# A change to a kernel

A Trainium2 kernel in raw Bass. Each change is traced through the code before it is run; then its result is given, and at the end why.

## The inputs

From the reference program:

~~~python
kernel_name = 'mk_adj_resnorm_d1_adj_r2_b74223'
_drawn_inputs = setup_inputs
def setup_inputs(seed: int=0):
    np.random.seed(seed)
    _w = jnp.asarray
    def _rec_inputs():
        import jax
        import jax.numpy as jnp
        _gk = jax.random.key(seed)
        x = -0.000125 + 0.9999 * jax.random.normal(jax.random.fold_in(_gk, 1), (16, 512, 512), jnp.float32)
        _a = jax.random.bernoulli(jax.random.fold_in(_gk, 2), 0.0078125, (16, 512, 512))
        _a = jnp.logical_or(_a, jnp.swapaxes(_a, -1, -2))
        _a = jnp.logical_or(_a, jnp.eye(512, dtype=bool))
        _af = _a.astype(jnp.float32)
        _af = _af * jax.random.uniform(jax.random.fold_in(_gk, 3), (16, 512, 512), jnp.float32, 0.05, 0.999994)
        adj = _af
        return (x, adj)
    x, adj = _rec_inputs()
    def _L0_gnn_setup():
        import jax, jax.numpy as jnp
        import numpy as np
        B, N, H, E = (64, 256, 512, 4)
        BN_EPS = 1e-05
        key = jax.random.key(seed)
        ks = jax.random.split(key, 6)
        x = jax.random.normal(ks[0], (B, N, H), dtype=jnp.float32)
        adj = jax.random.uniform(ks[1], (B, N, N), dtype=jnp.float32)
        stdv = 1.0 / np.sqrt(H)
        expert_w = jax.random.uniform(ks[2], (E, H, H), minval=-stdv, maxval=stdv, dtype=jnp.float32)
        r_std = 1.0 / np.sqrt(H)
        router_w = jax.random.uniform(ks[3], (H, E), minval=-r_std, maxval=r_std, dtype=jnp.float32)
        router_b = jax.random.uniform(ks[4], (E,), minval=-r_std, maxval=r_std, dtype=jnp.float32)
        bn_gamma = jnp.ones((E, H), dtype=jnp.float32)
        bn_beta = jnp.zeros((E, H), dtype=jnp.float32)
        return {'x': x, 'adj': adj, 'router_w': router_w, 'router_b': router_b, 'expert_w': expert_w, 'bn_gamma': bn_gamma, 'bn_beta': bn_beta}
    _L0_gnn_all = _L0_gnn_setup()
    _L0_gnn_in = {k: v for k, v in _L0_gnn_all.items() if k in ('router_w', 'router_b', 'expert_w', 'bn_gamma', 'bn_beta')}
    del _L0_gnn_all
    return {'x': x, 'adj': adj, 'L0_gnn_router_w': _L0_gnn_in['router_w'], 'L0_gnn_router_b': _L0_gnn_in['router_b'], 'L0_gnn_expert_w': _L0_gnn_in['expert_w'], 'L0_gnn_bn_gamma': _L0_gnn_in['bn_gamma'], 'L0_gnn_bn_beta': _L0_gnn_in['bn_beta']}
def setup_inputs(seed=0):
    import zlib
    import numpy as np
    out = dict(_drawn_inputs(seed))
    spreads = {'L0_gnn_bn_gamma': (1.0, 0.2), 'L0_gnn_bn_beta': (0.0, 0.1)}
    factors = {}
    for name, (base, spread) in spreads.items():
        noise = np.random.default_rng([zlib.crc32(name.encode()), seed]).standard_normal(out[name].shape)
        drawn = base * np.exp(spread * noise) if base else spread * noise
        out[name] = jnp.asarray(drawn.astype(out[name].dtype))
    for name, factor in factors.items():
        out[name] = (out[name] * factor).astype(out[name].dtype)
    return out
~~~

## The kernel

This version passes the check below. Lines that stand in the diff are not repeated here, as marked.

~~~python
from contextlib import ExitStack
import concourse.bass as bass
from concourse import mybir
P = 128
F32 = mybir.dt.float32
F32R = mybir.dt.float32r
I32 = mybir.dt.int32
ALU = mybir.AluOpType
ACT = mybir.ActivationFunctionType
AX_X = mybir.AxisListType.X
def build(nc, x, adj_t, w, router_wt, router_b, gamma, beta, out):
    B, N, H = x.shape
    E = w.shape[0]
    C = H // P
    SLOT = C * N
    LOADS = 4
    X0, OUT0, T0 = 0, 6, 6 + B
    SLOTS = T0 + 2
    BN_EPS = LN_EPS = 1e-5
    assert N == H == C * P
    x_by4 = x.rearrange("b (p c) h -> b p (c h)", c=C)
    adj_by4 = adj_t.rearrange("b (p c) n -> b p (c n)", c=C)
    w_v = w.rearrange("e (c p) k -> e p c k", p=P)
    x_rows = x.rearrange("b (c p) h -> b p c h", p=P)
    out_rows = out.rearrange("b (c p) h -> b p c h", p=P)
    with ExitStack() as ctx:
        def sb(name, shape, dt=F32):
            return ctx.enter_context(nc.sbuf_tensor(name, shape, dt))
        def sem(name):
            return ctx.enter_context(nc.semaphore(name))
        arena = sb("arena", [P, SLOTS * SLOT])
        base = nc.lookup_mloc("arena").addr
        def split_part(name, slot):
            return nc.alloc_sbuf_tensor_at(name, [P, C, N], F32R, offset=base + slot * SLOT * 4)
        xhi, xlo = split_part("xhi", 0), split_part("xlo", 1)
# ... lines 36 to 46 stand in the diff
        xsum = sb("xsum", [P, H])
        junk = sb("junk", [P, H])
        racc = sb("router_partial", [P, E])
        ones = sb("ones", [P, P])
        ident = sb("ident", [P, P])
        scores = sb("scores", [P, E])
        best = sb("best", [P, 1])
        rank = sb("rank", [P, E])
        high = sb("high", [P, 1])
        down = sb("down", [P, E])
        top1 = sb("top1", [P, B], I32)
        top1f = sb("top1f", [P, B])
        iota = sb("iota", [P, E])
        mask = sb("mask", [P, E, B])
        cnt = sb("cnt", [P, E])
        rcnt = sb("rcnt", [P, E])
        st6 = sb("bn_parts", [P, C, 6])
        half_sq = sb("half_sq", [P, C, 2])
        half_sum = sb("half_sum", [P, C, 2])
        mv = sb("sums_of_batch", [P, B, 2, C])
        tot = sb("expert_sums", [P, E, 2, C])
        avg = sb("expert_means", [P, E, 2, C])
        var = sb("expert_var", [P, E, C])
        std = sb("expert_std", [P, E, C])
# ... lines 71 to 87 stand in the diff
        xhi_done, ahi_done, whi_done, thi_done = sem("xhi_done"), sem("ahi_done"), sem("whi_done"), sem("thi_done")
        xlo_done, alo_done, wlo_done, tlo_done = sem("xlo_done"), sem("alo_done"), sem("wlo_done"), sem("tlo_done")
        xsum_step, xsum_done, racc_done = sem("xsum_step"), sem("xsum_done"), sem("racc_done")
        scores_done, scores_read = sem("scores_done"), sem("scores_read")
        best_done, rank_done, high_done, top1_done = sem("best_done"), sem("rank_done"), sem("high_done"), sem("top1_done")
        t_full = sem("t_full")
        t_used = sem("t_used")
        o_full = sem("o_full")
        o_kept = sem("o_kept")
        bn_done, half_step, mv_done = sem("bn_done"), sem("half_step"), sem("mv_done")
        coef_step = sem("coef_step")
        var_done, std_done = sem("var_done"), sem("std_done")
        coef_done = sem("coef_done")
        loaded_row = [sem(f"loaded_row{q}") for q in range(LOADS)]
        aff_v, aff_a = sem("aff_v"), sem("aff_a")
# ... lines 103 to 140 stand in the diff
                    j = j0 + q
# ... lines 142 to 192 stand in the diff
                    act.wait_ge(t_used, (C - 1) * (i - 1) + c + 1)
                elif not first:
                    act.wait_ge(o_full, C * i)
                nc.scalar.activation(thi[:, c, :], t_bank[c][:, :], ACT.Copy).then_inc(thi_done, 1)
            def keep(i):
                for c in range(C):
                    act.wait_ge(o_full, C * i + c + 1)
                    nc.scalar.activation(slot(OUT0 + i, c), o_bank[c][:, :], ACT.Copy).then_inc(o_kept, 1)
            def step(i, keeps=True, w=True, following=True, first=False):
                if keeps:
                    keep(i - 2)
                if w:
                    w_hi(i - 1, first=isinstance(i, int) and i == 1)
                if following:
                    x_hi(i + 1)
                t_hi(i, 0, first)
                if following:
# ... lines 210 to 224 stand in the diff
            def affine(j, q, first=False):
                if not first:
                    act.wait_ge(turned, C * (j - 1))
                for c in range(AFF_DVE, C):
# ... lines 229 to 234 stand in the diff
                    nc.scalar.activation(squares[c], slot(X0 + j, c), ACT.Square, bias=nm[q][:, c:c + 1],
                                         accum_out=ssq[q][:, c:c + 1]).then_inc(sq_done, 1)
                act.wait_ge(sq_done, C * (j + 1))
                if not (isinstance(j, int) and j < 2):
                    act.wait_ge(rs_done, j - 1)
                nc.scalar.activation(sd[q][:, :], ssq[q][:, :], ACT.Sqrt, bias=eps[:, 0:1],
                                     scale=1.0 / H).then_inc(sd_done, 1)
            act.wait_ge(coef_done, 1)
            affine(0, 0, first=True)
# ... lines 244 to 257 stand in the diff
            nc.vector.memset(eps[:, :], BN_EPS).then_inc(const_set, 1)
# ... lines 259 to 275 stand in the diff
                                        ALU.subtract).then_inc(tlo_done, 1)
            def route(i, first=False):
                if first:
                    dve.wait_ge(loaded_const, 64)
                else:
                    dve.wait_ge(scores_done, i)
                dve.wait_ge(xsum_done, i + 1)
                for e in range(E):
                    if e or not first:
# ... lines 285 to 297 stand in the diff
                dve.wait_ge(best_done, i + 1)
                nc.vector.scalar_tensor_tensor(rank[:, :], scores[:, :], best[:, 0:1], down[:, :], ALU.is_ge,
                                               ALU.mult).then_inc(rank_done, 1)
                dve.wait_ge(rank_done, i + 1)
                nc.vector.tensor_reduce(high[:, :], rank[:, :], AX_X, ALU.max).then_inc(high_done, 1)
                dve.wait_ge(high_done, i + 1)
                nc.vector.tensor_scalar(top1[:, bass.ds(i, 1)], high[:, :], -1.0, float(E), ALU.mult,
                                        ALU.add).then_inc(top1_done, 1)
            def bn(i, first=False):
                for c in range(C):
                    dve.wait_ge(o_kept, C * i + c + 1)
                    if not first and not c:
                        dve.wait_ge(mv_done, 2 * i)
                    nc.vector.bn_stats(st6[:, c, :], slot(OUT0 + i, c)).then_inc(bn_done, 1)
                m, v = (st6[:, :, :].rearrange("p c (h s) -> p c h s", h=2)[:, :, :, t] for t in (1, 2))
                dve.wait_ge(bn_done, C * (i + 1))
                nc.vector.tensor_tensor(half_sq[:, :, :], m, m, ALU.mult).then_inc(half_step, 1)
                nc.vector.tensor_tensor(mv[:, bass.ds(i, 1), 0].rearrange("p b c -> p (b c)"), m[:, :, 0], m[:, :, 1],
                                        ALU.add).then_inc(mv_done, 1)
                dve.wait_ge(half_step, 2 * i + 1)
                nc.vector.scalar_tensor_tensor(half_sum[:, :, :], half_sq[:, :, :], N / 2, v, ALU.mult,
                                               ALU.add).then_inc(half_step, 1)
# ... lines 320 to 331 stand in the diff
                if following:
                    a_lo(i + 1)
                t_lo(i, 1)
                t_lo(i, 2)
# ... lines 336 to 374 stand in the diff
            dve.wait_ge(std_done, 1)
            link(nc.vector.reciprocal(std[:, :, :], std[:, :, :]))
            link(nc.vector.tensor_tensor(ab[:, :, 0], std[:, :, :], gb[:, 0], ALU.mult))
            link(nc.vector.tensor_tensor(ab[:, :, 1], mean_e, ab[:, :, 0], ALU.mult))
            link(nc.vector.tensor_tensor(ab[:, :, 1], gb[:, 1], ab[:, :, 1], ALU.subtract))
            by_batch = prod.rearrange("p (s b e) -> p s b e", s=2 * C, b=B)
            link(nc.vector.tensor_tensor(
                by_batch,
                ab[:, :, :, :].rearrange("p e s c -> p (s c) e").unsqueeze(2).broadcast_to([P, 2 * C, B, E]),
                mask[:, :, :].rearrange("p e b -> p b e").unsqueeze(1).broadcast_to([P, 2 * C, B, E]), ALU.mult))
            nc.vector.tensor_reduce(abb[:, :, :, :].rearrange("p s c b -> p (s c) b"), by_batch, AX_X,
                                    ALU.add).then_inc(coef_done, 1)
            dve.wait_ge(coef_done, 1)
            def affine(j, q, first=False):
                if not first:
                    dve.wait_ge(turned, C * (j - 1))
                for c in range(AFF_DVE):
                    nc.vector.tensor_scalar(slot(T0 + q, c), slot(OUT0 + j, c), abb[:, 0, c, bass.ds(j, 1)],
                                            abb[:, 1, c, bass.ds(j, 1)], ALU.mult, ALU.add).then_inc(aff_v, 1)
            def rows(j, q, l):
                dve.wait_ge(loaded_row[l], (j - l) * (16 // LOADS) + 16)
                for c in range(C):
                    dve.wait_ge(turned, C * j + c + 1)
                    nc.vector.scalar_tensor_tensor(slot(X0 + j, c), bank[C * q + c][:, :], 0.0, slot(X0 + j, c), ALU.max,
# ... lines 399 to 411 stand in the diff
            affine(1, 1, first=True)
            rows(0, 0, 0)
            affine(2, 0)
            rows(1, 1, 1)
            final(0, 0)
            with dve.Fori(2, B - 5, 4) as j0:
                for u in range(4):
                    j, q = j0 + u, u % 2
                    affine(j + 1, 1 - q)
                    rows(j, q, (2 + u) % LOADS)
                    final(j - 1, 1 - q)
            affine(B - 1, 1)
            rows(B - 2, 0, (B - 2) % LOADS)
            final(B - 3, 1)
            rows(B - 1, 1, (B - 1) % LOADS)
            final(B - 2, 0)
            final(B - 1, 1)
        @block.tensor
        def _(pe):
            def product(dst, parts, start, stop):
                (shi, slo), (mhi, mlo) = parts
# ... lines 433 to 452 stand in the diff
                        mm = product(t_bank[h][:, :], ((xhi[:, m, cols], xlo[:, m, cols]), (ahi[:, m, :], alo[:, m, :])),
# ... lines 454 to 463 stand in the diff
                        mm = product(o_bank[k][:, :], ((whi[:, h, cols], wlo[:, h, cols]), (thi[:, h, :], tlo[:, h, :])),
                                     h == 0, h == C - 1)
                        if h == C - 1:
# ... lines 467 to 479 stand in the diff
                for n in range(C):
                    if not first:
                        pe.wait_ge(summed, C * (j - 2) + n + 1)
                    for k in range(C):
                        mm = nc.tensor.transpose(bank[C * q + n][:, k * P:(k + 1) * P],
                                                 arena[:, (T0 + q) * SLOT + k * N + n * P:][:, 0:P], ident[:, :])
                    mm.then_inc(turned, 1)
            pe.wait_ge(ident_set, 2)
            pe.wait_ge(o_kept, C * B)
            turn(0, 0, first=True)
            turn(1, 1, first=True)
            with pe.Fori(2, B - 1, 2) as j0:
                for q in range(2):
                    turn(j0 + q, q)
def kernel(x, adj, L0_gnn_router_w, L0_gnn_router_b, L0_gnn_expert_w, L0_gnn_bn_gamma, L0_gnn_bn_beta):
    import numpy as np
    import concourse.bacc as bacc
    from concourse import mybir as mb
    from concourse.bass_utils import run_bass_kernel_spmd
    E, H = L0_gnn_bn_gamma.shape
    layout = {
        "x": np.ascontiguousarray(x),
        "adj_t": np.ascontiguousarray(np.swapaxes(adj, 1, 2)),
        "w": np.ascontiguousarray(L0_gnn_expert_w),
        "router_wt": np.ascontiguousarray(np.transpose(L0_gnn_router_w)).reshape(-1),
        "router_b": np.ascontiguousarray(L0_gnn_router_b),
        "gamma": np.ascontiguousarray(np.transpose(np.reshape(L0_gnn_bn_gamma, (E, H // 128, 128)), (2, 0, 1))),
        "beta": np.ascontiguousarray(np.transpose(np.reshape(L0_gnn_bn_beta, (E, H // 128, 128)), (2, 0, 1))),
    }
    nc = bacc.Bacc("TRN2", target_bir_lowering=False, num_devices=1)
    aps = [nc.dram_tensor(f"{k}_dram", v.shape, mb.dt.float32, kind="ExternalInput").ap() for k, v in layout.items()]
    out = nc.dram_tensor("out_dram", layout["x"].shape, mb.dt.float32, kind="ExternalOutput").ap()
    build(nc, *aps, out)
    r = run_bass_kernel_spmd(nc, [{f"{k}_dram": v for k, v in layout.items()}], core_ids=[0])
    return r.results[0]["out_dram"]
~~~

## The check

Each version is built for the chip and then run in the instruction-level simulator with its race detector on. The run must end, and the outputs must be finite and agree with the reference within bounds. A version can fail by a data race, a semaphore race, a deadlock, NaN or inf, wrong values, a read of memory that it has not written, or a refusal by the build. The simulator fills memory that was never written with NaN and refuses most reads of bytes that still belong to an earlier tile.

## Change 1, to the kernel above

~~~diff
--- before.py
+++ after.py
@@ -36,11 +36,15 @@
         ahi, alo = split_part("ahi", 2), split_part("alo", 3)
         whi, wlo = split_part("whi", 4), split_part("wlo", 5)
         thi, tlo = split_part("thi", T0), split_part("tlo", T0 + 1)
+        xhi0, xlo0 = split_part("xhi0", OUT0), split_part("xlo0", OUT0 + 1)
+        ahi0, alo0 = split_part("ahi0", OUT0 + 2), split_part("alo0", OUT0 + 3)
+        whi_last, wlo_last = split_part("whi_last", 2), split_part("wlo_last", 3)
         def slot(s, c=None, n=1):
             if c is None:
                 return arena[:, bass.ds(s * SLOT, SLOT)]
             return arena[:, bass.ds(s * SLOT + c * N, n * N)]
-        x_stage, a_stage, w_stage = OUT0 + B - 2, OUT0 + B - 1, 5
+        by_chunk = arena[:, :].rearrange("p (s n) -> p s n", n=N)
+        x_stage, a_stage, w_stage, w_stage_last = OUT0 + B - 2, OUT0 + B - 1, 5, 3
         rw = sb("router_w_rows", [P, E, H])
         rb = sb("router_b_rows", [P, E])
         gb = sb("gamma_beta", [P, 2, E, C])
@@ -71,17 +75,18 @@
         ab = sb("scale_shift", [P, E, 2, C])
         abb = sb("scale_shift_of_batch", [P, 2, C, B])
         eps = sb("eps", [P, 1])
-        s1 = [sb(f"rowsum{q}", [P, C]) for q in range(2)]
-        nm = [sb(f"negmean{q}", [P, C]) for q in range(2)]
-        ssq = [sb(f"rowsq{q}", [P, C]) for q in range(2)]
-        sd = [sb(f"rowstd{q}", [P, C]) for q in range(2)]
-        rs = [sb(f"rowrstd{q}", [P, C]) for q in range(2)]
+        row_stats = sb("row_stats", [P, 6, 2, C])
+        s1, nm, ssq, sd, rs, nmr = ([row_stats[:, t, q] for q in range(2)] for t in range(6))
+        weight = xsum[:, 0:2 * E * B].rearrange("p (s e b) -> p s e b", s=2, e=E)
+        last_share = xsum[:, 2 * E * B:2 * E * (B + C)].rearrange("p (s e c) -> p s e c", s=2, e=E)
         prod = rw[:, 0, :]
         squares = [junk[:, :]] + [rw[:, e, :] for e in range(1, C)]
         bank = [ctx.enter_context(nc.psum_tensor(f"bank{i}", [P, 512], F32)) for i in range(8)]
         t_bank, o_bank = bank[:4], bank[4:]
         scores_ps = t_bank[C - 1]
         loaded_const = sem("loaded_const")
+        loaded_xc = [sem(f"loaded_x_chunk{c}") for c in range(C)]
+        loaded_ac = [sem(f"loaded_a_chunk{c}") for c in range(C)]
         loaded_x, loaded_a, loaded_w = sem("loaded_x"), sem("loaded_a"), sem("loaded_w")
         const_set = sem("const_set")
         ident_set = sem("ident_set")
@@ -103,38 +108,52 @@
         turned = sem("turned")
         summed = sem("summed")
         nm_done, sq_done, sd_done, rs_done = sem("nm_done"), sem("sq_done"), sem("sd_done"), sem("rs_done")
-        fin_done = sem("fin_done")
+        nmr_done = sem("nmr_done")
+        fin_done, fin_a = sem("fin_done"), sem("fin_a")
         stored = sem("stored")
         AFF_DVE = 2
         AFF_ACT = C - AFF_DVE
+        FIN_DVE = 3
+        FIN_ACT = C - FIN_DVE
         block = ctx.enter_context(nc.Block())
         @block.sync
         def _(sp):
-            def load_xa(i, first=False):
-                if not first:
-                    sp.wait_ge(xlo_done, i)
-                    sp.wait_ge(xsum_done, i)
+            def load_chunks(i):
+                for c in range(C):
+                    if i:
+                        sp.wait_ge(xlo_done, C * (i - 1) + c + 1)
+                        sp.wait_ge(xsum_done, i)
+                    sp.dma_start(slot(x_stage, c), x_by4[i, :, c * H:(c + 1) * H]).then_inc(loaded_xc[c], 16)
+                    if i:
+                        sp.wait_ge(alo_done, C * (i - 1) + c + 1)
+                    sp.dma_start(slot(a_stage, c), adj_by4[i, :, c * N:(c + 1) * N]).then_inc(loaded_ac[c], 16)
+            def load_xa(i):
+                sp.wait_ge(xlo_done, C * i)
+                sp.wait_ge(xsum_done, i)
                 sp.dma_start(slot(x_stage), x_by4[bass.ds(i, 1)].rearrange("b p f -> (b p) f")).then_inc(loaded_x, 16)
-                if not first:
-                    sp.wait_ge(alo_done, i)
+                sp.wait_ge(alo_done, C * i)
                 sp.dma_start(slot(a_stage), adj_by4[bass.ds(i, 1)].rearrange("b p f -> (b p) f")).then_inc(loaded_a, 16)
-            load_xa(0, first=True)
+            load_chunks(0)
             sp.dma_start(rw[:, :, :].rearrange("p e h -> p (e h)"), router_wt.partition_broadcast(P)).then_inc(loaded_const, 16)
             sp.dma_start(rb[:, :], router_b.partition_broadcast(P)).then_inc(loaded_const, 16)
             sp.dma_start(gb[:, 0], gamma).then_inc(loaded_const, 16)
             sp.dma_start(gb[:, 1], beta).then_inc(loaded_const, 16)
-            load_xa(1)
+            load_chunks(1)
             with sp.Fori(2, B) as i:
                 load_xa(i)
             def load_rows(j, q):
                 sp.dma_start(slot(X0 + j).rearrange("p (c h) -> p c h", c=C),
                              x_rows[bass.ds(j, 1)].rearrange("b p c h -> (b p) c h")).then_inc(loaded_row[q], 16)
             def store_rows(j):
-                sp.wait_ge(fin_done, C * (j + 1))
+                sp.wait_ge(fin_done, FIN_DVE * (j + 1))
+                sp.wait_ge(fin_a, FIN_ACT * (j + 1))
                 sp.dma_start(out_rows[bass.ds(j, 1)].rearrange("b p c h -> (b p) c h"),
                              slot(X0 + j).rearrange("p (c h) -> p c h", c=C)).then_inc(stored, 16)
             sp.wait_ge(t_full, C * B)
-            for j in range(LOADS):
+            for j in range(2):
+                load_rows(j, j)
+            sp.wait_ge(o_full, C * B)
+            for j in range(2, LOADS):
                 load_rows(j, j)
             with sp.Fori(0, B - 2 * LOADS + 1, LOADS) as j0:
                 for q in range(LOADS):
@@ -142,51 +161,77 @@
                     sp.wait_ge(summed, C * (j + 1))
                     load_rows(j + LOADS, q)
                     store_rows(j)
-            for j in range(B - LOADS, B):
+            for j in range(B - LOADS, B - 1):
                 store_rows(j)
-            sp.wait_ge(stored, 16 * B)
+            for h in range(2):
+                sp.wait_ge(fin_done, FIN_DVE * (B - 1) + (C // 2 if h == 0 else FIN_DVE))
+                if h:
+                    sp.wait_ge(fin_a, FIN_ACT * B)
+                cs = slice(h * C // 2, (h + 1) * C // 2)
+                sp.dma_start(out_rows[B - 1, :, cs, :],
+                             slot(X0 + B - 1).rearrange("p (c h) -> p c h", c=C)[:, cs, :]).then_inc(stored, 16)
+            sp.wait_ge(stored, 16 * (B + 1))
         @block.gpsimd
         def _(pool):
             nc.gpsimd.memset(ident[:, :], 0.0).then_inc(ident_set, 1)
             pool.wait_ge(ident_set, 1)
             nc.gpsimd.affine_select(out=ident[:, :], in_=ident[:, :], compare_op=ALU.not_equal, fill=1.0, base=0,
                                     pattern=[[-1, P]], channel_multiplier=1).then_inc(ident_set, 1)
-            def load_w(i, first=False):
+            def load_w(i, first=False, last=False):
                 pool.wait_ge(top1_done, i + 1)
-                if not first:
+                if last:
+                    pool.wait_ge(t_full, C * B)
+                elif not first:
                     pool.wait_ge(o_full, C * i)
                 e = pool.value_load(top1[0:1, bass.ds(i, 1)], min_val=0, max_val=E - 1)
-                pool.dma_start(slot(w_stage).rearrange("p (c k) -> p c k", c=C),
-                             w_v[bass.ds(e, 1)].rearrange("e p c k -> (e p) c k")).then_inc(loaded_w, 16)
-            def sum_x(i, first=False):
-                pool.wait_ge(loaded_x, 16 * (i + 1))
-                if not first:
+                pool.dma_start(slot(w_stage_last if last else w_stage).rearrange("p (c k) -> p c k", c=C),
+                               w_v[bass.ds(e, 1)].rearrange("e p c k -> (e p) c k")).then_inc(loaded_w, 16)
+            def sum_x(i, chunks=False):
+                if chunks:
+                    pool.wait_ge(loaded_xc[0], 16 * (i + 1))
+                    pool.wait_ge(loaded_xc[1], 16 * (i + 1))
+                else:
+                    pool.wait_ge(loaded_x, 16 * (i - 1))
+                if not (chunks and i == 0):
                     pool.wait_ge(racc_done, E * i)
                 nc.gpsimd.tensor_tensor(xsum[:, :], slot(x_stage, 0), slot(x_stage, 1), ALU.add).then_inc(xsum_step, 1)
                 for c in range(2, C):
+                    if chunks:
+                        pool.wait_ge(loaded_xc[c], 16 * (i + 1))
                     pool.wait_ge(xsum_step, (C - 2) * i + c - 1)
                     nc.gpsimd.tensor_tensor(xsum[:, :], xsum[:, :], slot(x_stage, c),
                                             ALU.add).then_inc(xsum_done if c == C - 1 else xsum_step, 1)
-            sum_x(0, first=True)
-            sum_x(1)
+            sum_x(0, chunks=True)
+            sum_x(1, chunks=True)
             load_w(0, first=True)
             with pool.Fori(1, B - 1) as i:
                 sum_x(i + 1)
                 load_w(i)
-            load_w(B - 1)
+            load_w(B - 1, last=True)
         @block.scalar
         def _(act):
-            def split_hi(dst, stage, loaded, used, used_at, done, i, first=False):
-                act.wait_ge(loaded, 16 * (i + 1))
-                if not first:
-                    act.wait_ge(used, used_at)
-                nc.scalar.activation(dst[:, :, :].rearrange("p c n -> p (c n)"), slot(stage), ACT.Copy).then_inc(done, 1)
-            def x_hi(i, first=False):
-                split_hi(xhi, x_stage, loaded_x, t_full, C * i, xhi_done, i, first)
-            def a_hi(i, first=False):
-                split_hi(ahi, a_stage, loaded_a, t_full, C * i, ahi_done, i, first)
-            def w_hi(i, first=False):
-                split_hi(whi, w_stage, loaded_w, o_full, C * i, whi_done, i, first)
+            def x_hi(i):
+                act.wait_ge(loaded_x, 16 * (i - 1))
+                act.wait_ge(t_full, C * i)
+                for c in range(C):
+                    nc.scalar.activation(xhi[:, c, :], slot(x_stage, c), ACT.Copy).then_inc(xhi_done, 1)
+            def a_hi(i):
+                act.wait_ge(loaded_a, 16 * (i - 1))
+                act.wait_ge(t_full, C * i)
+                for c in range(C):
+                    nc.scalar.activation(ahi[:, c, :], slot(a_stage, c), ACT.Copy).then_inc(ahi_done, 1)
+            def chunk_hi(i, c, x_part, a_part):
+                act.wait_ge(loaded_xc[c], 16 * (i + 1))
+                nc.scalar.activation(x_part[:, c, :], slot(x_stage, c), ACT.Copy).then_inc(xhi_done, 1)
+                act.wait_ge(loaded_ac[c], 16 * (i + 1))
+                nc.scalar.activation(a_part[:, c, :], slot(a_stage, c), ACT.Copy).then_inc(ahi_done, 1)
+            def w_hi(i, first=False, last=False):
+                act.wait_ge(loaded_w, 16 * (i + 1))
+                if not first and not last:
+                    act.wait_ge(o_full, C * i)
+                for c in range(C):
+                    nc.scalar.activation((whi_last if last else whi)[:, c, :], slot(w_stage_last if last else w_stage, c),
+                                         ACT.Copy).then_inc(whi_done, 1)
             def t_hi(i, c, first=False):
                 act.wait_ge(t_full, C * i + c + 1)
                 if not first and c < C - 1:
@@ -210,15 +255,21 @@
                     a_hi(i + 1)
                 for c in range(1, C):
                     t_hi(i, c, first)
-            x_hi(0, first=True)
-            a_hi(0, first=True)
-            step(0, keeps=False, w=False, first=True)
+            for c in range(C):
+                chunk_hi(0, c, xhi0, ahi0)
+            for c in range(C - 1):
+                chunk_hi(1, c, xhi, ahi)
+            t_hi(0, 0, first=True)
+            t_hi(0, 1, first=True)
+            chunk_hi(1, C - 1, xhi, ahi)
+            t_hi(0, 2, first=True)
+            t_hi(0, 3, first=True)
             step(1, keeps=False)
             with act.Fori(2, B - 1) as i:
                 step(i)
             step(B - 1, following=False)
             keep(B - 2)
-            w_hi(B - 1)
+            w_hi(B - 1, last=True)
             keep(B - 1)
             act.wait_ge(var_done, 1)
             nc.scalar.activation(std[:, :, :], var[:, :, :], ACT.Sqrt, bias=eps[:, 0:1]).then_inc(std_done, 1)
@@ -229,6 +280,12 @@
                     nc.scalar.activation(slot(T0 + q, c), slot(OUT0 + j, c), ACT.Identity,
                                          bias=abb[:, 1, c, bass.ds(j, 1)],
                                          scale=abb[:, 0, c, bass.ds(j, 1)]).then_inc(aff_a, 1)
+            def final(j, q):
+                act.wait_ge(nmr_done, j + 1)
+                for c in range(FIN_DVE, C):
+                    y = by_chunk[:, bass.ds((X0 + j) * C + c, 1), :].rearrange("p a n -> p (a n)")
+                    nc.scalar.activation(y, y, ACT.Identity, bias=nmr[q][:, c:c + 1],
+                                         scale=rs[q][:, c:c + 1]).then_inc(fin_a, 1)
             def rows(j, q):
                 act.wait_ge(nm_done, j + 1)
                 for c in range(C):
@@ -244,14 +301,19 @@
             affine(1, 1, first=True)
             rows(0, 0)
             affine(2, 0)
+            final(0, 0)
             rows(1, 1)
             with act.Fori(2, B - 3, 2) as j0:
                 for q in range(2):
                     affine(j0 + q + 1, 1 - q)
+                    final(j0 + q - 1, 1 - q)
                     rows(j0 + q, q)
             affine(B - 1, 1)
+            final(B - 3, 1)
             rows(B - 2, 0)
+            final(B - 2, 0)
             rows(B - 1, 1)
+            final(B - 1, 1)
         @block.vector
         def _(dve):
             nc.vector.memset(ones[:, :], 1.0).then_inc(const_set, 1)
@@ -259,17 +321,28 @@
             for e in range(E):
                 nc.vector.memset(iota[:, e:e + 1], float(e)).then_inc(const_set, 1)
                 nc.vector.memset(down[:, e:e + 1], float(E - e)).then_inc(const_set, 1)
-            def flat(t):
-                return t[:, :, :].rearrange("p c n -> p (c n)")
+            def lo(dst, src, hi, c):
+                return nc.vector.tensor_tensor(dst[:, c, :], slot(src, c), hi[:, c, :].bitcast(F32), ALU.subtract)
             def x_lo(i):
-                dve.wait_ge(xhi_done, i + 1)
-                nc.vector.tensor_tensor(flat(xlo), slot(x_stage), flat(xhi).bitcast(F32), ALU.subtract).then_inc(xlo_done, 1)
+                for c in range(C):
+                    dve.wait_ge(xhi_done, C * i + c + 1)
+                    lo(xlo, x_stage, xhi, c).then_inc(xlo_done, 1)
             def a_lo(i):
-                dve.wait_ge(ahi_done, i + 1)
-                nc.vector.tensor_tensor(flat(alo), slot(a_stage), flat(ahi).bitcast(F32), ALU.subtract).then_inc(alo_done, 1)
-            def w_lo(i):
-                dve.wait_ge(whi_done, i + 1)
-                nc.vector.tensor_tensor(flat(wlo), slot(w_stage), flat(whi).bitcast(F32), ALU.subtract).then_inc(wlo_done, 1)
+                for c in range(C):
+                    dve.wait_ge(ahi_done, C * i + c + 1)
+                    lo(alo, a_stage, ahi, c).then_inc(alo_done, 1)
+            def chunk_lo(i, c, x_parts, a_parts):
+                dve.wait_ge(xhi_done, C * i + c + 1)
+                lo(x_parts[1], x_stage, x_parts[0], c).then_inc(xlo_done, 1)
+                dve.wait_ge(ahi_done, C * i + c + 1)
+                lo(a_parts[1], a_stage, a_parts[0], c).then_inc(alo_done, 1)
+            def w_lo(i, last=False):
+                for c in range(C):
+                    dve.wait_ge(whi_done, C * i + c + 1)
+                    if last:
+                        lo(wlo_last, w_stage_last, whi_last, c).then_inc(wlo_done, 1)
+                    else:
+                        lo(wlo, w_stage, whi, c).then_inc(wlo_done, 1)
             def t_lo(i, c):
                 dve.wait_ge(thi_done, C * i + c + 1)
                 nc.vector.tensor_tensor(tlo[:, c, :], t_bank[c][:, :], thi[:, c, :].bitcast(F32),
@@ -285,13 +358,13 @@
                         dve.wait_ge(racc_done, E * i + e)
                     nc.vector.tensor_tensor_reduce(junk[:, :], xsum[:, :], rw[:, e, :], 1.0, 0.0, ALU.mult, ALU.add,
                                                    racc[:, e:e + 1]).then_inc(racc_done, 1)
-            def pick(i, first=False):
+            def pick(i, first=False, bank=scores_ps):
                 dve.wait_ge(scores_done, i + 1)
                 if first:
                     dve.wait_ge(const_set, 2 + 2 * E)
                 else:
                     dve.wait_ge(top1_done, i)
-                nc.vector.scalar_tensor_tensor(scores[:, :], scores_ps[:, 0:E], 1.0 / N, rb[:, :], ALU.mult,
+                nc.vector.scalar_tensor_tensor(scores[:, :], bank[:, 0:E], 1.0 / N, rb[:, :], ALU.mult,
                                                ALU.add).then_inc(scores_read, 1)
                 dve.wait_ge(scores_read, i + 1)
                 nc.vector.tensor_reduce(best[:, :], scores[:, :], AX_X, ALU.max).then_inc(best_done, 1)
@@ -320,12 +393,12 @@
                 dve.wait_ge(half_step, 2 * i + 2)
                 nc.vector.tensor_tensor(mv[:, bass.ds(i, 1), 1].rearrange("p b c -> p (b c)"), half_sum[:, :, 0],
                                         half_sum[:, :, 1], ALU.add).then_inc(mv_done, 1)
-            def step(i, stats=True, w=True, following=True, first=False):
+            def step(i, stats=True, picks=True, following=True):
                 if stats:
                     bn(i - 2, first=isinstance(i, int) and i == 2)
-                if w:
-                    w_lo(i - 1)
-                pick(i, first)
+                if picks:
+                    pick(i)
+                w_lo(i - 1)
                 if following:
                     x_lo(i + 1)
                 t_lo(i, 0)
@@ -336,39 +409,54 @@
                 if following:
                     route(i + 1)
                 t_lo(i, 3)
-            x_lo(0)
-            a_lo(0)
+            for c in range(C):
+                chunk_lo(0, c, (xhi0, xlo0), (ahi0, alo0))
             route(0, first=True)
-            step(0, stats=False, w=False, first=True)
-            step(1, stats=False)
+            for c in range(C - 1):
+                chunk_lo(1, c, (xhi, xlo), (ahi, alo))
+            t_lo(0, 0)
+            t_lo(0, 1)
+            chunk_lo(1, C - 1, (xhi, xlo), (ahi, alo))
+            t_lo(0, 2)
+            t_lo(0, 3)
+            pick(0, first=True, bank=o_bank[0])
+            route(1)
+            pick(1, bank=o_bank[1])
+            step(1, stats=False, picks=False)
             step(2)
             with dve.Fori(3, B - 1) as i:
                 step(i)
             step(B - 1, following=False)
             bn(B - 2)
-            w_lo(B - 1)
+            w_lo(B - 1, last=True)
             count = [0]
             def link(ins):
                 count[0] += 1
                 ins.then_inc(coef_step, 1)
                 dve.wait_ge(coef_step, count[0])
             dve.wait_ge(top1_done, B)
+            dve.wait_ge(mv_done, 2 * (B - 1))
             link(nc.vector.tensor_copy(top1f[:, :], top1[:, :]))
             link(nc.vector.tensor_tensor(mask[:, :, :], iota[:, :].unsqueeze(2).broadcast_to([P, E, B]),
                                          top1f[:, :].unsqueeze(1).broadcast_to([P, E, B]), ALU.is_equal))
             link(nc.vector.tensor_reduce(cnt[:, :], mask[:, :, :], AX_X, ALU.add))
             link(nc.vector.tensor_scalar(cnt[:, :], cnt[:, :], 1.0, None, ALU.max))
             link(nc.vector.reciprocal(rcnt[:, :], cnt[:, :]))
+            for s, scale in enumerate((0.5, 1.0 / N)):
+                link(nc.vector.scalar_tensor_tensor(weight[:, s], mask[:, :, :], scale,
+                                                    rcnt[:, :].unsqueeze(2).broadcast_to([P, E, B]), ALU.mult, ALU.mult))
+            for s in range(2):
+                by_expert = prod[:, 0:E * C * (B - 1)].rearrange("p (e c b) -> p e c b", e=E, c=C)
+                link(nc.vector.tensor_tensor(
+                    by_expert, mv[:, 0:B - 1, s].rearrange("p b c -> p c b").unsqueeze(1).broadcast_to([P, E, C, B - 1]),
+                    weight[:, s, :, 0:B - 1].unsqueeze(2).broadcast_to([P, E, C, B - 1]), ALU.mult))
+                link(nc.vector.tensor_reduce(tot[:, :, s], by_expert, AX_X, ALU.add))
             bn(B - 1)
             dve.wait_ge(mv_done, 2 * B)
-            by_expert = prod.rearrange("p (e s b) -> p e s b", e=E, s=2 * C)
-            link(nc.vector.tensor_tensor(
-                by_expert, mv[:, :, :, :].rearrange("p b s c -> p (s c) b").unsqueeze(1).broadcast_to([P, E, 2 * C, B]),
-                mask[:, :, :].unsqueeze(2).broadcast_to([P, E, 2 * C, B]), ALU.mult))
-            link(nc.vector.tensor_reduce(tot[:, :, :, :].rearrange("p e s c -> p e (s c)"), by_expert, AX_X, ALU.add))
-            for s, scale in enumerate((0.5, 1.0 / N)):
-                link(nc.vector.scalar_tensor_tensor(avg[:, :, s], tot[:, :, s], scale,
-                                                    rcnt[:, :].unsqueeze(2).broadcast_to([P, E, C]), ALU.mult, ALU.mult))
+            for s in range(2):
+                link(nc.vector.tensor_tensor(last_share[:, s], mv[:, B - 1, s].unsqueeze(1).broadcast_to([P, E, C]),
+                                             weight[:, s, :, B - 1].unsqueeze(2).broadcast_to([P, E, C]), ALU.mult))
+                link(nc.vector.tensor_tensor(avg[:, :, s], tot[:, :, s], last_share[:, s], ALU.add))
             mean_e, sq_e = avg[:, :, 0], avg[:, :, 1]
             link(nc.vector.tensor_tensor(var[:, :, :], mean_e, mean_e, ALU.mult))
             nc.vector.tensor_tensor(var[:, :, :], sq_e, var[:, :, :], ALU.subtract).then_inc(var_done, 1)
@@ -399,13 +487,15 @@
                                                    ALU.add, accum_out=s1[q][:, c:c + 1]).then_inc(summed, 1)
                 dve.wait_ge(summed, C * (j + 1))
                 if not (isinstance(j, int) and j < 2):
-                    dve.wait_ge(fin_done, C * (j - 1))
+                    dve.wait_ge(fin_done, FIN_DVE * (j - 1))
+                    dve.wait_ge(fin_a, FIN_ACT * (j - 1))
                 nc.vector.tensor_scalar(nm[q][:, :], s1[q][:, :], -1.0 / H, None, ALU.mult).then_inc(nm_done, 1)
             def final(j, q):
                 dve.wait_ge(sd_done, j + 1)
                 nc.vector.reciprocal(rs[q][:, :], sd[q][:, :]).then_inc(rs_done, 1)
                 dve.wait_ge(rs_done, j + 1)
-                for c in range(C):
+                nc.vector.tensor_tensor(nmr[q][:, :], nm[q][:, :], rs[q][:, :], ALU.mult).then_inc(nmr_done, 1)
+                for c in range(FIN_DVE):
                     nc.vector.tensor_scalar(slot(X0 + j, c), slot(X0 + j, c), nm[q][:, c:c + 1], rs[q][:, c:c + 1],
                                             ALU.add, ALU.mult).then_inc(fin_done, 1)
             affine(0, 0, first=True)
@@ -433,20 +523,26 @@
                 nc.tensor.matmul(dst, shi, mhi, start=start, stop=False)
                 nc.tensor.matmul(dst, shi, mlo, start=False, stop=False)
                 return nc.tensor.matmul(dst, slo, mhi, start=False, stop=stop)
-            def aggregate(i, first=False):
-                pe.wait_ge(alo_done, i + 1)
+            def score(i, dst):
+                pe.wait_ge(racc_done, E * (i + 1))
+                nc.tensor.matmul(dst[:, 0:E], ones[:, :], racc[:, :], start=True, stop=True).then_inc(scores_done, 1)
+            def aggregate_0():
+                for m in range(C):
+                    pe.wait_ge(alo_done, m + 1)
+                    for h in range(C):
+                        cols = slice(h * P, (h + 1) * P)
+                        mm = product(t_bank[h][:, :], ((xhi0[:, m, cols], xlo0[:, m, cols]), (ahi0[:, m, :], alo0[:, m, :])),
+                                     m == 0, m == C - 1)
+                        if m == C - 1:
+                            mm.then_inc(t_full, 1)
+            def aggregate(i, scores=True):
+                pe.wait_ge(alo_done, C * (i + 1))
                 for h in range(C):
-                    if not first:
-                        pe.wait_ge(tlo_done, C * (i - 1) + h + 1)
-                    if h == 1:
-                        if not first:
-                            pe.wait_ge(tlo_done, C * i)
-                        else:
-                            pe.wait_ge(const_set, 1)
-                        pe.wait_ge(racc_done, E * (i + 1))
-                        nc.tensor.matmul(scores_ps[:, 0:E], ones[:, :], racc[:, :], start=True,
-                                         stop=True).then_inc(scores_done, 1)
-                    if h == C - 1:
+                    pe.wait_ge(tlo_done, C * (i - 1) + h + 1)
+                    if scores and h == 1:
+                        pe.wait_ge(tlo_done, C * i)
+                        score(i, scores_ps)
+                    if scores and h == C - 1:
                         pe.wait_ge(scores_read, i + 1)
                     for m in range(C):
                         cols = slice(h * P, (h + 1) * P)
@@ -454,10 +550,12 @@
                                      m == 0, m == C - 1)
                     mm.then_inc(t_full, 1)
             def project(i, first=False):
-                pe.wait_ge(wlo_done, i + 1)
-                if not first:
+                if first:
+                    pe.wait_ge(scores_read, 2)
+                else:
                     pe.wait_ge(o_kept, C * i)
                 for h in range(C):
+                    pe.wait_ge(wlo_done, C * i + h + 1)
                     pe.wait_ge(tlo_done, C * i + h + 1)
                     for k in range(C):
                         cols = slice(k * P, (k + 1) * P)
@@ -467,13 +565,24 @@
                             mm.then_inc(o_full, 1)
                     if h < C - 1:
                         mm.then_inc(t_used, 1)
-            aggregate(0, first=True)
-            aggregate(1)
+            aggregate_0()
+            pe.wait_ge(const_set, 1)
+            score(0, o_bank[0])
+            aggregate(1, scores=False)
+            score(1, o_bank[1])
             project(0, first=True)
             with pe.Fori(2, B) as i:
                 aggregate(i)
                 project(i - 1)
-            project(B - 1)
+            pe.wait_ge(wlo_done, C * B)
+            pe.wait_ge(tlo_done, C * B)
+            for k in range(C):
+                pe.wait_ge(o_kept, C * (B - 2) + k + 1)
+                for h in range(C):
+                    cols = slice(k * P, (k + 1) * P)
+                    mm = product(o_bank[k][:, :], ((whi_last[:, h, cols], wlo_last[:, h, cols]), (thi[:, h, :], tlo[:, h, :])),
+                                 h == 0, h == C - 1)
+                mm.then_inc(o_full, 1)
             def turn(j, q, first=False):
                 pe.wait_ge(aff_v, AFF_DVE * (j + 1))
                 pe.wait_ge(aff_a, AFF_ACT * (j + 1))
~~~

### Trace

1. Hunks in order.
 - Aliases: `xhi0..alo0` on slots 6-9, `whi_last`/`wlo_last` on slots 2/3, `w_stage_last = 3`, `by_chunk`.
 - `row_stats` replaces ten small tensors; `weight` and `last_share` lie in `xsum`; new `loaded_xc`, `loaded_ac`, `nmr_done`, `fin_a`.
 - SP: chunked loads of images 0 and 1, rows loaded in two phases, the last store halved.
 - Pool: `load_w(last=True)` waits on `t_full`; `sum_x` goes by chunk.
 - ACT: splits per chunk, new prologue, `final` for chunk 3.
 - DVE: splits per chunk, `pick` before `w_lo`, early expert sums, `final` for chunks 0-2 plus `nmr`.
 - PE: `aggregate_0`, scores 0 and 1 in `o_bank`, the last projection k-outer.

2. Constants and space: B=16, C=4, SLOT=2048, OUT0=6, T0=22, SLOTS=24, x_stage=20, a_stage=21. `row_stats` is 6·2·4·4 = 192 bytes against ten 16-byte tensors, so the difference is small. `weight` takes 128 floats and `last_share` 32, which is 160 of the 512 in `xsum`.

3. Prologue loads. Can chunk c of image 1 overwrite a chunk still being read? `sp.wait_ge(xlo_done, C * (i - 1) + c + 1)` and `xsum_done` cover ACT, DVE and Pool; `alo_done` covers adj. `loaded_xc[c]` goes 16 then 32, with the second load ordered behind the consumption of the first. `load_xa(2)` waits xlo_done 8, and `x_hi(2)` waits loaded_x 16, its first increment. The numbers agree.

4. `aggregate_0`: m outer, h inner, four open groups in four separate banks. The Trainium skill's PSUM page makes a starting matmul clear bits only in its own bank, so these groups do not disturb each other. PE waits `alo_done, m + 1`; on DVE each chunk's xlo precedes its alo, and alo also waits for ACT's `ahi_done`. Could that leave xlo in flight? `chunk_lo` issues the xlo subtraction, then a held-up alo subtraction; VectorE's queue is strict FIFO and the next operation starts after the pipe empties, so alo's completion follows xlo's. Slots 6-9 are first overwritten by `keep(0..3)`, each behind `o_full`, which PE raises after `aggregate_0`.

5. Scores 0 and 1: PE writes `o_bank[0]` after racc_done 4, then `aggregate(1, scores=False)`, then `o_bank[1]` after racc_done 8. DVE runs pick(0), route(1), pick(1). route(1) waits scores_done 1 and xsum_done 2, both available. `project(0)` waits scores_read 2 before writing those banks. There is no cycle.

6. Middle trip i=5: PE `aggregate(5)` waits alo_done 24 and tlo_done 20, writes its score, and waits scores_read 6 at h=3. DVE does bn(3), pick(5), w_lo(4). bn(3) waits o_kept from ACT's keep(3), fed by project(3) in the previous PE trip. `project(4)` then waits wlo_done 17..20, and ACT's w_hi(4) supplies whi_done. The order advances without a cycle.

7. The last weight load. Old wait for image 15: `pool.wait_ge(o_full, C * i)` = 60, the end of project(14). New wait: `pool.wait_ge(t_full, C * B)` = 64, the end of aggregate(15). As to bytes: slots 2 and 3 held ahi and alo, whose last reader is aggregate(15), so that access is closed.

8. The removed wait also ordered something else: the semaphore `loaded_w`. Is load_w(14) certain to have landed when load_w(15) is issued? load_w(14) waits top1_done 15 and o_full 56, then starts; its consumer is `act.wait_ge(loaded_w, 240)` in w_hi(14). load_w(15) waits top1_done 16 and t_full 64, neither of which names `loaded_w`.

9. Follow both backwards. PE trip 15 runs aggregate(15) before project(14). aggregate(15) needs alo_done 64 (`a_lo(15)` in step 14), tlo_done 60 (step 14), and scores_read 16. That is pick(15), and DVE step 15 now runs bn(13), `pick(i)`, then `w_lo(i - 1)`. bn(13) needs keep(13); ACT step 15 does `keep(i - 2)` before `w_hi(i - 1)`. So t_full 64 and top1_done 16 can both be reached while ACT stands at its wait for 240. The old order, w_lo(14) before pick(15), would have supplied an edge; the diff removed that too.

10. Consequence: load_w(14) takes `loaded_w` from 224 to 240 and load_w(15) from 240 to 256, and both can be in flight. The wait for 240 can be met by some increments of each. Does the Pool queue order them? The Trainium skill's DMA page says the 16 engines finish independently, that completion is not in issue order, and that two in-flight DMAs on one semaphore let the earlier wait pass early; it asks for one semaphore per slot. The kernel itself gives row loads four semaphores. No printed line orders the two. On a typical schedule load_w(14) has all of aggregate(15) to land, so values would probably be right; the missing edge is what a checker of order sees.

11. Last projection: waits wlo_done 64 and tlo_done 64, then o_kept 57..60 for banks k=0..3. keep(14) supplies these before w_hi(15), and keep(15) waits o_full 61..64. Row loads into slots 2 and 3 wait o_full 64. These counts hold.

12. Expert sums: `mv_done` 30 guards images 0-14. `by_expert` uses 4·4·15 = 240 floats of `prod`, shapes [P,4,4,15], three free dims. The last share is added after mv_done 32, and every step is linked. The algebra equals the old scaled sum.

13. Final phase: ACT final(j-1) waits nmr_done j from DVE final(j-1), which follows DVE rows(j); that waits fin_a j-1, ACT's previous trip. There is no cycle. rs and nmr are reused at j+2 behind that fin_a wait. Stores: 12 + 3 + 2 = 17, matching `16 * (B + 1)`; the first half waits fin_done 47, which covers chunks 0 and 1.

14. Weighing: buffers, banks, counts and progress all close. The one open place is `loaded_w`, where load_w(14) and load_w(15) raise one semaphore without order against the wait for 240. A semaphore race is the forecast. The remaining doubt is whether the checker takes DMAs of one queue as ordered, in which case the version would pass.

Verdict before the run: it fails with a semaphore race (chance of passing: 36 in 100).

### Result

The version failed with a semaphore race.

~~~text
SemaphoreRace: Pool (I-376) increments semaphore 111:loaded_w from 240 to 256 and is not ordered after Activation (I-568)'s wait for it >= 240, which can be met by Pool (I-358) (incremented it to 240) and also by this update: on hardware the wait may pass after either.
~~~

## Trying a fix

Steps 8 to 10 found this. I-358 is load_w(14), I-376 load_w(15) and I-568 w_hi(14)'s wait for 240. The new `t_full` wait orders nothing against it. A separate semaphore for the last load cures that and keeps its early start.

~~~diff
--- before.py
+++ after.py
@@ -89,4 +89,5 @@
         loaded_ac = [sem(f"loaded_a_chunk{c}") for c in range(C)]
         loaded_x, loaded_a, loaded_w = sem("loaded_x"), sem("loaded_a"), sem("loaded_w")
+        loaded_w_last = sem("loaded_w_last")
         const_set = sem("const_set")
         ident_set = sem("ident_set")
@@ -186,5 +187,6 @@
                 e = pool.value_load(top1[0:1, bass.ds(i, 1)], min_val=0, max_val=E - 1)
                 pool.dma_start(slot(w_stage_last if last else w_stage).rearrange("p (c k) -> p c k", c=C),
-                               w_v[bass.ds(e, 1)].rearrange("e p c k -> (e p) c k")).then_inc(loaded_w, 16)
+                               w_v[bass.ds(e, 1)].rearrange("e p c k -> (e p) c k")).then_inc(
+                                   loaded_w_last if last else loaded_w, 16)
             def sum_x(i, chunks=False):
                 if chunks:
@@ -227,5 +229,8 @@
                 nc.scalar.activation(a_part[:, c, :], slot(a_stage, c), ACT.Copy).then_inc(ahi_done, 1)
             def w_hi(i, first=False, last=False):
-                act.wait_ge(loaded_w, 16 * (i + 1))
+                if last:
+                    act.wait_ge(loaded_w_last, 16)
+                else:
+                    act.wait_ge(loaded_w, 16 * (i + 1))
                 if not first and not last:
                     act.wait_ge(o_full, C * i)
~~~

`loaded_w` now ends at 240, so only the counted loads can meet w_hi(14)'s wait, and w_hi(15) waits for the sole increment of `loaded_w_last`, to 16. Slots 2 and 3 stay guarded by `t_full` 64, and no wait is added that could close a cycle. One more semaphore is needed, with room likely. The remaining risk is a second fault in the final phase or the early sums that this message hid; their printed counts close. Chance of passing: 87 in 100.

The patched version passed the check.

The run confirms that a semaphore of its own for the last weight load cures the reported race in the simulator (the patched version was not run on a chip). It adds no order beyond what is needed and keeps the early start, the load into slot 3 and the `pick` order. It gives up one semaphore; that there would be room for it was only a likelihood when the patch was written, and the build accepted it. The fear of a second fault that the check would report did not come true.

## Why change 1 failed

The rule: an increment that a wait for at least a count did not count, but by which that wait can also be met, is safe only when it is ordered after that wait, or after the increments that the wait counted. It matters here because, by the DMA page, the 16 engines finish independently, so the place of two DMAs on one queue supplies neither order. Before the change, the last load's `o_full` wait and `w_lo` before `pick` in DVE's `step` each supplied the first order.

A run on a chip could go wrong: the DMA page says engine completions of two DMAs in flight on one semaphore can fill an earlier wait's count before the earlier data has landed. `w_hi(14)` could then read stale bytes in slot 5. It was not run on a chip; load_w(14) usually has much of aggregate(15) in which to land, so this is probably rare.

The trace in hindsight. The forecast was right, by the true cause, and steps 8 to 10 decided it. One reason in step 4 is too strong: the vector page says that a next operation that is not held starts before the pipe is empty, so that alo's completion follows xlo's rests on the in-order queue, and the patched version relies on the same order. The result settles the doubt in step 14: the checker does not take the two Pool DMAs as ordered against ACT's wait. The patched version keeps the early load into slot 3, the `pick` order and the new aliases, which agrees with steps 3 to 7 and 11 to 13 for the simulator.

To carry over. When a DMA's start wait is exchanged for an earlier one because its destination moved, check also that the new start is still ordered after the consumer's wait on the previous increments of the DMA's semaphore, or after those increments themselves. Where it follows neither, restore one of these orders or give the DMA a semaphore of its own.
